# A change to a kernel

A Trainium2 kernel in Tile. Each change is traced through the code before it is run; then its result is given, and at the end why.

## The inputs

From the reference program:

~~~python
kernel_name = 'mk_seq_postln_d1_jaxref_r4_40f791'
~~~

The reference program's inputs, by name, type and shape:

~~~text
L0_attn_hidden_states: float32 [16, 512, 256]
L0_attn_Wq: float32 [256, 256]
L0_attn_bq: float32 [256]
L0_attn_Wk: float32 [256, 256]
L0_attn_bk: float32 [256]
L0_attn_Wv: float32 [256, 256]
L0_attn_bv: float32 [256]
L0_attn_Wo: float32 [256, 256]
L0_attn_bo: float32 [256]
L0_ffn_w_gate: float32 [704, 256]
L0_ffn_w_up: float32 [704, 256]
L0_ffn_w_down: float32 [256, 704]
~~~

## The kernel

This version passes the check below. Lines that stand in the diff are not repeated here, as marked.

~~~python
from contextlib import ExitStack
import concourse.bass as bass
import concourse.tile as tile
from concourse import mybir
from concourse.masks import make_identity
from concourse._compat import with_exitstack
# ... lines 7 to 19 stand in the diff
LN_EPS = 1e-5
HI_MASK = 0x7FFFF000
MAGIC = 1.5 * 2.0**22
# ... lines 23 to 34 stand in the diff
        return self.tile[key]
# ... lines 36 to 42 stand in the diff
    def __init__(self):
        self.ops = []
    def op(self, eng, us, due, fn, ins=(), outs=(), holds=(), table=None, port=None, name=""):
        o = Op()
        o.eng, o.us, o.fn, o.due, o.table, o.name = eng, us, fn, due, table, name
        o.port = eng == "POOL" if port is None else port
        o.preds, o.succs, o.new, o.bufs, o.end = set(), [], [], [], None
        ins = [x if isinstance(x, tuple) else (x, None) for x in ins]
        outs = [x if isinstance(x, tuple) else (x, None) for x in outs]
        for b, key in ins:
            for k, w in b.last.items():
                if key is None or k is None or k == key:
                    o.preds.add(w)
        for b, key in outs:
            if b not in o.new:
                o.new.append(b)
            for k, w in b.last.items():
                if key is None or k is None or k == key:
                    o.preds.add(w)
            for k, rs in b.reads.items():
                if key is None or k is None or k == key:
                    o.preds.update(rs)
        for b, key in ins:
            b.reads.setdefault(key, []).append(o)
        for b, key in outs:
            b.last[key] = o
            b.reads[key] = []
        for b in holds:
            if b not in o.new:
                o.new.append(b)
        for b in {id(b): b for b in [b for b, _ in ins + outs] + list(holds)}.values():
            b.users += 1
            o.bufs.append(b)
        o.preds.discard(o)
        for p in o.preds:
            p.succs.append(o)
        o.left = len(o.preds)
        o.at = len(self.ops)
        self.ops.append(o)
        return o
    def order(self):
        free, tables, rings, out = {}, {}, {}, []
        port = 0.0
        ready = {}
        for o in self.ops:
            if o.left == 0:
                ready.setdefault(o.eng, []).append(o)
        ends = {}
        def start(o, at):
            if o.port:
                at = max(at, port)
            for p in o.preds:
                at = max(at, p.end + (LAG if p.eng != o.eng else 0.0))
            taken = {}
            for b in o.new:
                if id(b) in ends:
                    continue
                key = id(b.args[0]), b.tag
                ring, n = rings.setdefault(key, []), taken.get(key, 0)
                taken[key] = n + 1
                if len(ring) + n >= b.bufs:
                    left, end = ends[id(ring[n - b.bufs])]
                    if left:
                        return None
                    at = max(at, end + LAG)
            return at
        while len(out) < len(self.ops):
            best = None
            for eng, ops in ready.items():
                at = free.get(eng, 0.0)
                c = [(t, o) for o in ops if (t := start(o, at)) is not None]
                if not c:
                    continue
                first = min(t for t, _ in c)
                t, o = min(((t, o) for t, o in c if t <= first + 0.02), key=lambda x: (x[1].due, x[1].at))
                if best is None or t < best[0]:
                    best = t, o
            assert best is not None, "no operation can start"
            t, o = best
            us = o.us
            if o.table and tables.get(o.eng) != o.table:
                us += 1.3 if o.eng in tables else 0.0
                tables[o.eng] = o.table
            o.start, o.end = t, t + us
            free[o.eng] = o.end
            if o.port:
                port = o.end
            ready[o.eng].remove(o)
            for b in o.new:
                if id(b) not in ends:
                    rings[id(b.args[0]), b.tag].append(b)
            for b in o.bufs:
                left, end = ends.get(id(b), (b.users, 0.0))
                ends[id(b)] = left - 1, max(end, o.end)
            for s in o.succs:
                s.left -= 1
                if s.left == 0:
                    ready.setdefault(s.eng, []).append(s)
            out.append(o)
        return out
def t_pe(n):
    return 2 * (n / 1200.0 + 0.002)
def t_dve(n):
    return 0.065 + n / 960.0
def t_act(n):
    return 0.06 + n / 1200.0
def t_ts(n):
    return 0.065 + n / 1920.0
def t_pool(n):
    return 0.04 + n / 525.0
@with_exitstack
def tile_favor_fp4_block(
    ctx: ExitStack,
    tc: tile.TileContext,
    hidden: bass.AP,
    Wq: bass.AP,
    bq: bass.AP,
    Wk: bass.AP,
    bk: bass.AP,
    Wv: bass.AP,
    bv: bass.AP,
    Wo: bass.AP,
    bo: bass.AP,
    w_gate: bass.AP,
    w_up: bass.AP,
    w_down: bass.AP,
    out: bass.AP,
):
    nc = tc.nc
    B, L, D = hidden.shape
    FF = w_gate.shape[0]
    TPB = L // P
    PPB = TPB // 2
    NP = B * PPB
    DC = D // P
# ... lines 178 to 198 stand in the diff
        return ap.unsqueeze(2).to_broadcast([ap.shape[0], ap.shape[1], n])
    def twice(ap):
# ... lines 201 to 206 stand in the diff
    def load_x(b, due):
        x = buf([TPB, D], "x", 4, f"x_{b}")
        op("SP", 0.1, due, lambda: nc.sync.dma_start(x.tile, hidden[b].rearrange("(t p) d -> p t d", p=P)),
           outs=[x])
        op(f"DMA:x{b}" if b < 4 else "DMA", (6.0, 9.0, 16.0, 18.0, 3.5)[min(b, 4)], due, lambda: None, outs=[x])
        if b == 1:
            op("SP", 0.1, due, load_wo)
        xs[b] = x
    w_qkv = const.tile([P, DC, D3], F32, name="w_qkv")
    b_qkv = const.tile([P, D3], F32, name="b_qkv")
    w_o = const.tile([P, DC, D], F32, name="w_o")
    b_o = const.tile([P, D], F32, name="b_o")
    ident = const.tile([P, P], F32, name="ident")
    neg_half = const.tile([P, 2], F32, name="neg_half")
    eps2 = const.tile([P, 2], F32, name="eps2")
    tiny = const.tile([P, FF // BLK], F32, name="tiny")
# ... lines 223 to 234 stand in the diff
            self.users, self.last, self.reads = 0, {}, {}
    def loaded(name, at):
# ... lines 237 to 248 stand in the diff
                b.make()
            o.fn()
            o.fn = lambda: None
        for i, (w, bias) in enumerate(((Wq, bq), (Wk, bk), (Wv, bv))):
            nc.scalar.dma_start(w_qkv[:, :, i * D : (i + 1) * D], w.rearrange("(c p) n -> p c n", p=P))
            nc.sync.dma_start(b_qkv[:, i * D : (i + 1) * D], bias.partition_broadcast(P))
        for i, w in enumerate((w_gate, w_up)):
            nc.scalar.dma_start(
                gu_raw[:, i * NR : (i + 1) * NR, :], w[: NR * P].rearrange("(c p) k -> p c k", p=P)
            )
            nc.sync.dma_start(gu_raw[i * TR : (i + 1) * TR, 2 * NR, :], w[NR * P :])
        nc.scalar.dma_start(dn_raw, w_down.rearrange("(c p) k -> p c k", p=P))
    def load_wo():
        nc.sync.dma_start(w_o, Wo.rearrange("(c p) n -> p c n", p=P))
        nc.sync.dma_start(b_o, bo.partition_broadcast(P))
    def fill():
        make_identity(nc, ident)
        nc.gpsimd.memset(neg_half, -0.5)
        nc.gpsimd.memset(eps2, LN_EPS)
        nc.gpsimd.memset(tiny, -1e-12 * UP)
        nc.gpsimd.memset(magic[:, 0:1], MAGIC / 2.0)
        nc.gpsimd.memset(magic[:, 1:2], -MAGIC / 2.0)
        nc.gpsimd.memset(magic[:, 2:3], MAGIC_U)
        nc.gpsimd.memset(mask, 1.0)
        nc.gpsimd.affine_select(
            out=mask, in_=mask, compare_op=ALU.is_ge, fill=0.0,
            base=0, pattern=[[-HD, P // HD], [0, HD]], channel_multiplier=1,
        )
        nc.gpsimd.affine_select(
# ... lines 278 to 318 stand in the diff
        tt, gt, act = nc.vector.tensor_tensor, nc.gpsimd.tensor_tensor, nc.scalar.activation
        stt = nc.vector.scalar_tensor_tensor
# ... lines 321 to 333 stand in the diff
        op("DVE", d, due, lambda: tt(x(), x(), m(), ALU.add), ins=[M], outs=[X], port=True)
        op("ACT", a, due, lambda: act(x(), x(), AF.Abs), outs=[X])
        op("DVE", d, due, lambda: tt(w(), x(), w(), ALU.is_gt), ins=[X], outs=[pw])
        op("DVE", d, due, lambda: stt(m(), w(), 31.5, m(), ALU.add, ALU.mult), ins=[pw], outs=[M])
# ... lines 338 to 345 stand in the diff
                pt = psum("pt", f"pwT{i}{c}")
# ... lines 347 to 415 stand in the diff
        st = buf([2, 6], "st", 2, f"st_{name}")
        def stats():
            for u in range(2):
                nc.vector.bn_stats(st[:, u, :], r[:, u, :])
        def spread():
            for u in range(2):
                nc.vector.bn_aggr(mv[:, u, :], st[:, u, :])
            nc.vector.scalar_tensor_tensor(ve.tile, mv[:, :, 1], 1.0, eps2, ALU.mult, ALU.add)
        op("DVE", 0.67, due, stats, ins=[r], outs=[st])
        op("DVE", 0.35, due, spread, ins=[st], outs=[mv, ve], port=True)
        op("POOL", 0.7, due, lambda: nc.gpsimd.tensor_tensor(rstd.tile, ve.tile, neg_half, ALU.pow),
           ins=[ve], outs=[rstd])
        op("DVE", 0.08, due, lambda: nc.vector.scalar_tensor_tensor(
            nb.tile, mv[:, :, 0], -1.0, rstd.tile, ALU.mult, ALU.mult), ins=[mv, rstd], outs=[nb], port=True)
        def apply():
            for u in range(2):
                nc.scalar.activation(
                    dst[:, u, :], r[:, u, :], AF.Identity, bias=nb[:, u : u + 1], scale=rstd[:, u : u + 1]
                )
        op("ACT", 1.0, due, apply, ins=[r, nb, rstd], outs=[dst])
    qks, vs, Ms = {}, {}, {}
    def project(b, p, due):
        n = f"{b}_{p}"
        if p == 0:
            qks[b] = buf([TPB, D2], "qk", 2, f"qk_{b}")
            vs[b] = buf([TPB, D], "v", 2, f"v_{b}")
        x, qk, v = xs[b], qks[b], vs[b]
        xT = transposed(
            lambda: [x[:, 2 * p + u, c * P : (c + 1) * P] for u in range(2) for c in range(DC)],
            "xT", f"xT_{n}", due, [x],
        )
        for u in range(2):
            t = 2 * p + u
            pqk = psum("pm", f"pqk_{n}_{u}")
            for c in range(DC):
                op("PE", t_pe(D2), due, lambda c=c, u=u, pqk=pqk: nc.tensor.matmul(
                    pqk.tile, xT[:, 2 * u + c, :], w_qkv[:, c, :D2], start=c == 0, stop=c == DC - 1
                ), ins=[xT, wqkv_in], outs=[pqk], holds=[qk])
            op("DVE", t_dve(D2), due, lambda t=t, pqk=pqk: nc.vector.tensor_tensor(
                qk[:, t, :], pqk.tile, b_qkv[:, :D2], ALU.add), ins=[pqk], outs=[(qk, t)])
        pv = psum("pm", f"pv_{n}")
        def mm_v():
            for u in range(2):
                for c in range(DC):
                    nc.tensor.matmul(
                        pv[:, u * D : (u + 1) * D], xT[:, 2 * u + c, :], w_qkv[:, c, D2:],
                        start=c == 0, stop=c == DC - 1,
                    )
        op("PE", 2 * DC * t_pe(D), due, mm_v, ins=[xT, wqkv_in], outs=[pv], holds=[v])
        op("DVE", t_dve(2 * D), due, lambda: nc.vector.tensor_tensor(
            v[:, 2 * p : 2 * p + 2, :], pu(pv.tile), twice(b_qkv[:, D2:]), ALU.add
        ), ins=[pv], outs=[(v, p)])
        G = 2 * 2 * H
        mx = buf([G], "mx", 3, f"mx_{n}")
        qk3 = lambda: qk[:, 2 * p : 2 * p + 2, :].rearrange("p u (g e) -> p (u g) e", e=HD)
        op("DVE", t_dve(2 * D2), due, lambda: nc.vector.tensor_reduce(mx.tile, qk3(), AX.X, ALU.max),
           ins=[(qk, 2 * p), (qk, 2 * p + 1)], outs=[mx])
        for u in range(2):
            g = slice(u * 2 * H, (u + 1) * 2 * H)
            op("POOL", t_pool(D2), due, lambda g=g: nc.gpsimd.tensor_tensor(
                qk3()[:, g, :], qk3()[:, g, :], bcast(mx[:, g], HD), ALU.subtract
            ), ins=[mx], outs=[(qk, 2 * p + u)])
    def features(b, due):
        qk = qks[b]
        G = TPB * 2 * H
        s = buf([G], "fs", 2, f"fs_{b}")
        r = buf([G], "fr", 2, f"fr_{b}")
        flat = lambda: qk.tile.rearrange("p t d -> p (t d)")
        op("ACT", t_act(TPB * D2), due, lambda: nc.scalar.activation(flat(), flat(), AF.Exp),
           outs=[qk], table="exp", name="exp")
        op("DVE", t_dve(TPB * D2), due, lambda: nc.vector.tensor_reduce(
            s.tile, flat().rearrange("p (g e) -> p g e", e=HD), AX.X, ALU.add), ins=[qk], outs=[s])
        def recip():
            s3 = s.tile.rearrange("p (t j g) -> p t j g", t=TPB, j=2)
            nc.vector.tensor_scalar(
                s3[:, :, 0, :], s3[:, :, 0, :], 1.0 + FAVOR_EPS, FAVOR_EPS * FAVOR_EPS, ALU.mult, ALU.add
            )
            nc.vector.tensor_scalar(s3[:, :, 1, :], s3[:, :, 1, :], FAVOR_EPS, None, ALU.add)
            nc.vector.reciprocal(r.tile, s.tile)
        op("DVE", 1.2, due, recip, outs=[s, r], port=True)
        for t in range(TPB):
            def scale(t=t):
                f3 = qk[:, t, :].rearrange("p (g e) -> p g e", e=HD)
                nc.gpsimd.tensor_tensor(f3, f3, bcast(r[:, t * 2 * H : (t + 1) * 2 * H], HD), ALU.mult)
            op("POOL", t_pool(D2), due, scale, ins=[r], outs=[(qk, t)])
    def key_values(b, due):
        qk, v = qks[b], vs[b]
        pkv = psum("pm", f"pkv_{b}")
        def mm_kv():
            for c in range(DC):
                cols = slice(c * P, (c + 1) * P)
                for t in range(TPB):
                    nc.tensor.matmul(
                        pkv[:, cols], v[:, t, cols], qk[:, t, D + c * P : D + (c + 1) * P],
                        start=t == 0, stop=t == TPB - 1,
                    )
        kvT = buf([DC, P], "kvT", 2, f"kvT_{b}")
        op("PE", DC * TPB * t_pe(P), due, mm_kv, ins=[qk, v], outs=[pkv], holds=[kvT], name="kv")
        op("DVE", t_dve(DC * P), due, lambda: nc.vector.tensor_tensor(
            kvT.tile, pkv[:, : DC * P].rearrange("p (c k) -> p c k", c=DC), twice(mask2), ALU.mult
        ), ins=[pkv], outs=[kvT])
        pm = psum("pm", f"pM_{b}")
        def mm_M():
            for c in range(DC):
                nc.tensor.matmul(
                    pm[:, c * D : (c + 1) * D], kvT[:, c, :], w_o[:, c, :], start=True, stop=True
                )
        M = buf([DC, D], "M", 2, f"M_{b}")
        op("PE", DC * t_pe(D), due, mm_M, ins=[kvT, wo_in], outs=[pm], holds=[M])
        op("ACT", t_act(DC * D), due, lambda: nc.scalar.copy(
            M.tile.rearrange("p c d -> p (c d)"), pm.tile), ins=[pm], outs=[M])
        Ms[b] = M
    st = {}
    def attend(b, p, due):
        i = b * PPB + p
        two = slice(2 * p, 2 * p + 2)
        x, qk, M = xs[b], qks[b], Ms[b]
        qT = transposed(
            lambda: [qk[:, 2 * p + u, c * P : (c + 1) * P] for u in range(2) for c in range(DC)],
            "qT", f"qT_{i}", due, [(qk, 2 * p), (qk, 2 * p + 1)],
        )
        xb = buf([2, D], "xb", 2, f"xb_{i}")
        op("POOL", 1.4, due, lambda: nc.gpsimd.tensor_tensor(xb.tile, x[:, two, :], twice(b_o), ALU.add),
           ins=[x, wo_in], outs=[xb])
        pa = psum("pm", f"pa_{i}")
        def mm_a():
            for u in range(2):
                for c in range(DC):
                    nc.tensor.matmul(
# ... lines 545 to 551 stand in the diff
        x1 = buf([2, D], "x1", 2 * LEAD + 4, f"x1_{i}")
        norm(r, x1, f"a{i}", due)
# ... lines 554 to 599 stand in the diff
                        ), ins=[xqT, wguT_b[c]], outs=[ps_], holds=[h, sq], name="gate_up")
                g = buf([F2], "g", 3, f"g_{i}_{u}_{k}")
                op("ACT", t_act(F2), due, lambda g=g, pg=pg: nc.scalar.activation(
# ... lines 603 to 643 stand in the diff
    for b in range(B):
        d = due_at(PPB * b)
        load_x(b, d - 6 * PAIR)
        for p in range(PPB):
            project(b, p, d + (p - 3) * PAIR)
        features(b, d - PAIR)
        key_values(b, d - 0.8 * PAIR)
# ... lines 651 to 668 stand in the diff
        for o in plan.order():
            for b in o.new:
                b.make()
            o.fn()
_INS = [
    "L0_attn_hidden_states",
    "L0_attn_Wq",
    "L0_attn_bq",
    "L0_attn_Wk",
    "L0_attn_bk",
    "L0_attn_Wv",
    "L0_attn_bv",
    "L0_attn_Wo",
    "L0_attn_bo",
    "L0_ffn_w_gate",
    "L0_ffn_w_up",
    "L0_ffn_w_down",
]
_OUTS = [((16, 512, 256), "float32")]
def kernel(**inputs):
    import numpy as _np
    import concourse.bacc as _bacc
    import concourse.tile as _tile
    from concourse import mybir as _mybir
    from concourse.bass_utils import run_bass_kernel_spmd as _run
    nc = _bacc.Bacc("TRN2", target_bir_lowering=False, num_devices=1)
    arrays, args = {}, []
    for name in _INS:
        a = _np.ascontiguousarray(inputs[name])
        arrays[f"in_{name}_dram"] = a
        args.append(nc.dram_tensor(f"in_{name}_dram", a.shape, _mybir.dt.from_np(a.dtype), kind="ExternalInput").ap())
    for i, (shape, dtype) in enumerate(_OUTS):
        dt = _mybir.dt.from_np(_np.dtype(dtype))
        args.append(nc.dram_tensor(f"out_{i}_dram", shape, dt, kind="ExternalOutput").ap())
    with _tile.TileContext(nc) as tc:
        tile_favor_fp4_block(tc, *args)
    r = _run(nc, [arrays], core_ids=[0])
    got = tuple(r.results[0][f"out_{i}_dram"] for i in range(len(_OUTS)))
    return got[0]
~~~

## The check

Each version is built for the chip and then run in the instruction-level simulator with its race detector on. The run must end, and the outputs must be finite and agree with the reference within bounds. A version can fail by a data race, a semaphore race, a deadlock, NaN or inf, wrong values, a read of memory that it has not written, or a refusal by the build. The simulator fills memory that was never written with NaN and refuses most reads of bytes that still belong to an earlier tile. Tile gives a tile its slot at its first write; tiles of one tag take their slots in the order in which the code first writes them, while other ready work may be reordered; a deadlock over slots is found when the kernel is built. The race detector takes semaphore waits and drains, with what follows from them, as order. Queue order serves between TensorE's matmuls and transposes, except in the row-tile case below; on another engine it does not order a compute instruction's write after an earlier compute instruction's read, whatever the distance. It also counts as data races, when nothing orders them, two engines on one PSUM bank and 32-partition quadrant, reads included; two matmuls from different row tiles of one tiling mode into one bank and quadrant; and two Pool instructions in which different Q7 cores both read or both write the same 16 partitions, the cores being counted from each operand's start partition. A wait on an engine's compute instruction covers its earlier compute instructions. Most reads of SBUF or PSUM bytes last written under another tensor's name are refused, padding included.

## Change 1, to the kernel above

~~~diff
--- before.py
+++ after.py
@@ -7,13 +7,14 @@
 F32 = mybir.dt.float32
 I32 = mybir.dt.int32
 U16 = mybir.dt.uint16
+BF16 = mybir.dt.bfloat16
 AF = mybir.ActivationFunctionType
 ALU = mybir.AluOpType
 AX = mybir.AxisListType
 P = 128
 HD = 16
 BLK = 16
-LEAD = 5
+LEAD = 3
 LAG = 0.3
 PAIR = 25.0
 FAVOR_EPS = 1e-6
@@ -23,12 +24,13 @@
 MG_MUL = 2.0**22 / 6.0
 MG_ADD = 2.0**22 * 4.0 / 3.0
 TIE = 1.0 - 2.0**-21
-BIG, UP = 2.0**126, 2.0**46
+BIG, UP = 2.0**126, 2.0**80
 MAGIC_U = 1.5 * 2.0**29
 UNTIE = 1.0 + 2.0**-17
 class Buf:
-    def __init__(self, pool, shape, tag, bufs, name):
+    def __init__(self, pool, shape, tag, bufs, name, dtype=F32):
         self.args = pool, shape, name
+        self.dtype = dtype
         self.tag, self.bufs, self.tile = tag, bufs, None
         self.users, self.last, self.reads = 0, {}, {}
     def __getitem__(self, key):
@@ -36,7 +38,7 @@
     def make(self):
         if self.tile is None:
             pool, shape, name = self.args
-            self.tile = pool.tile(shape, F32, tag=self.tag, name=name, bufs=self.bufs)
+            self.tile = pool.tile(shape, self.dtype, tag=self.tag, name=name, bufs=self.bufs)
 class Op:
     __slots__ = ("eng", "us", "fn", "due", "preds", "succs", "left", "bufs", "new", "start", "end", "table", "port", "name", "at")
 class Plan:
@@ -178,21 +180,25 @@
     H = D // HD
     D2, D3 = 2 * D, 3 * D
     F2 = FF // 2
-    NA, CA, NB, CB = 4, 128, 2, 96
-    assert NA * CA + NB * CB == FF and L % (2 * P) == 0 and DC == 2
-    CHUNKS = [(i * CA, CA) for i in range(NA)] + [(NA * CA + i * CB, CB) for i in range(NB)]
+    assert L % (2 * P) == 0 and DC == 2
     NR = FF // P
     TR = FF - NR * P
     assert 2 * TR == P
     NW = 2 * NR + 1
+    FX = FF + TR
+    NG = 2 * NR + 1
     const = ctx.enter_context(tc.tile_pool(name="const", bufs=1))
     sb = ctx.enter_context(tc.tile_pool(name="sb", bufs=2))
     ps = ctx.enter_context(tc.tile_pool(name="ps", bufs=2, space=bass.MemoryType.PSUM))
-    NFF = 8
+    dr = ctx.enter_context(tc.tile_pool(name="dr", bufs=2, space=bass.MemoryType.DRAM))
+    NFF = 6
     plan = Plan()
     op = plan.op
-    def buf(shape, tag, bufs, name):
-        return Buf(sb, [P] + list(shape), tag, bufs, name)
+    def buf(shape, tag, bufs, name, dtype=F32):
+        return Buf(sb, [P] + list(shape), tag, bufs, name, dtype)
+    def dma(name, us, due, fn, ins=(), outs=()):
+        op("SP", 0.4, due, fn, ins=ins, outs=outs)
+        op("DMA:" + name, us, due, lambda: None, ins=ins, outs=outs)
     def psum(tag, name):
         return Buf(ps, [P, 4, P] if tag == "pt" else [P, 512], tag, {"pt": 2, "pg": 4, "pm": 2}[tag], name)
     def bcast(ap, n):
@@ -201,6 +207,8 @@
         return ap.unsqueeze(1).to_broadcast([ap.shape[0], 2, ap.shape[1]])
     def upper(ap):
         return ap.bitcast(U16).rearrange("p (n t) -> p n t", t=2)[:, :, 1]
+    def lower(ap):
+        return ap.bitcast(U16).rearrange("p (n t) -> p n t", t=2)[:, :, 0]
     def pu(ap):
         return ap.rearrange("p (u d) -> p u d", u=2)
     xs = {}
@@ -223,12 +231,16 @@
     magic = const.tile([P, 3], F32, name="magic")
     mask = const.tile([P, P // HD, HD], F32, name="mask")
     mask2 = mask.rearrange("p g d -> p (g d)")
-    w_guT = const.tile([P, DC, 2 * FF], F32, name="w_guT")
-    w_dT = const.tile([P, len(CHUNKS), D], F32, name="w_dT")
-    gu_raw = const.tile([P, NW, D], F32, name="wgu")
-    dn_raw = const.tile([P, DC, FF], F32, name="wdn")
-    gu = gu_raw.rearrange("p c k -> p (c k)")
-    dn = dn_raw.rearrange("p c k -> p (c k)")
+    w_guT = const.tile([P, DC, 2 * FX], F32, name="w_guT")
+    w_dT = const.tile([P, NR + 1, D], F32, name="w_dT")
+    def big(name):
+        return buf([2, NG * P], "big", 2, name)
+    assert NW * D == 2 * NG * P and DC * FF == NG * P
+    gu_b, dn_b = big("wgu"), big("wdn")
+    gu_flat = lambda: gu_b.tile.rearrange("p a b -> p (a b)")
+    gu_rows = lambda: gu_flat().rearrange("p (c k) -> p c k", k=D)
+    dn_flat = lambda: dn_b[:, 0, :]
+    dn_rows = lambda: dn_flat().rearrange("p (c k) -> p c k", k=FF)
     class Fixed(Buf):
         def __init__(self, name):
             self.tag, self.bufs, self.tile, self.args = name, 1, True, (None, None, name)
@@ -237,12 +249,16 @@
         b = Fixed(name)
         op("DMA:" + name, at, 0.0, lambda: None, outs=[b])
         return b
-    wqkv_in, wo_in, wgu_in, wdn_in = (
-        loaded(n, t) for n, t in (("wqkv", 7.0), ("wo", 14.0), ("wgu", 13.0), ("wdn", 16.0))
-    )
+    wqkv_in, wo_in = (loaded(n, t) for n, t in (("wqkv", 7.0), ("wo", 14.0)))
+    NGU, NDN = NW * D // F2, DC * FF // F2
+    op("DMA:wgu", 13.0, 0.0, lambda: None, outs=[(gu_b, k) for k in range(NGU)])
+    op("DMA:wdn", 16.0, 0.0, lambda: None, outs=[(dn_b, k) for k in range(NDN)])
     wguT_b = [Fixed(f"wguT{i}") for i in range(2)]
     wdT_b = Fixed("wdT")
     def load_all():
+        gu_b.make()
+        dn_b.make()
+        gu_raw, dn_raw = gu_rows(), dn_rows()
         head = [o for o in plan.ops if o.eng == "SP"][:1]
         for o in head:
             for b in o.new:
@@ -278,41 +294,39 @@
             out=mask, in_=mask, compare_op=ALU.is_ge, fill=0.0,
             base=HD - 1, pattern=[[HD, P // HD], [0, HD]], channel_multiplier=-1,
         )
-    def weight_scales(src, src_b, name, due):
-        n = src.shape[1]
+    def weight_scales(src, src_b, n, at, name, due):
         nb = n // BLK
-        amax, scale, hi, lo, inv = (
-            const.tile([P, nb], F32, name=t + name) for t in ("wam", "wsc", "whi", "wlo", "win")
-        )
-        sc_b = Fixed("scales" + name)
+        part = lambda i: dn_b[:, 1, at + i * nb : at + (i + 1) * nb]
+        sc_b = dn_b, "s" + name
         fast = 0.065 + nb / 960.0
         op("DVE", t_dve(n), due, lambda: nc.vector.tensor_reduce(
-            amax, src.rearrange("p (g e) -> p g e", e=BLK), AX.X, ALU.max,
+            part(0), src().rearrange("p (g e) -> p g e", e=BLK), AX.X, ALU.max,
             apply_absolute_value=True,
-        ), ins=[src_b], outs=[sc_b])
-        def split(v):
+        ), ins=[(src_b, k) for k in range(n // F2)], outs=[sc_b])
+        def split(v, hi, lo):
             nc.vector.tensor_scalar(hi.bitcast(I32), v.bitcast(I32), HI_MASK, None, ALU.bitwise_and)
             nc.vector.tensor_tensor(lo, v, hi, ALU.subtract)
         def rest():
+            amax, scale, hi, lo, inv = (part(i) for i in range(5))
             nc.vector.tensor_scalar(scale, amax, 1.0 / 6.0, None, ALU.mult)
-            split(scale)
+            split(scale, hi, lo)
             nc.vector.scalar_tensor_tensor(amax, hi, -6.0, amax, ALU.mult, ALU.add)
             nc.vector.scalar_tensor_tensor(amax, lo, -6.0, amax, ALU.mult, ALU.add)
             nc.vector.scalar_tensor_tensor(scale, amax, 1.0 / 6.0, scale, ALU.mult, ALU.add)
             nc.vector.tensor_scalar(scale, scale, 1e-12, None, ALU.max)
-            split(scale)
+            split(scale, hi, lo)
             nc.vector.reciprocal(inv, scale)
             nc.vector.tensor_scalar(scale, scale, -1.0 / 32.0, None, ALU.mult)
         op("DVE", 10 * fast + 0.0063 * nb, due, rest, outs=[sc_b], port=True)
-        return (scale, hi, lo, inv), sc_b
+        return lambda i: part(i + 1), sc_b
     def fp4_exact(src, src_b, scales, sc_b, k, name, due):
         at = k * F2
         def of(i):
-            return bcast(scales[i][:, at // BLK : (at + F2) // BLK], BLK)
+            return bcast(scales(i)[:, at // BLK : (at + F2) // BLK], BLK)
         def b3(ap):
             return ap.rearrange("p (g e) -> p g e", e=BLK)
-        s = src[:, at : at + F2]
-        s3 = b3(s)
+        s = lambda: src()[:, at : at + F2]
+        s3 = lambda: b3(s())
         xm, pr = (buf([FF], "ff", NFF, f"{t}_{name}{k}") for t in ("wxm", "wpr"))
         pw = psum("pg", f"pw_{name}{k}")
         d, g, a = t_dve(F2), t_pool(F2), t_act(F2)
@@ -321,13 +335,13 @@
         X, M = (xm, "x"), (xm, "m")
         x, m = (lambda: xm[:, :F2]), (lambda: xm[:, F2:])
         p, w = (lambda: pr[:, :F2]), (lambda: pw[:, :F2])
-        op("DVE", d, due, lambda: tt(b3(x()), s3, of(3), ALU.mult),
+        op("DVE", d, due, lambda: tt(b3(x()), s3(), of(3), ALU.mult),
            ins=[(src_b, k), sc_b], outs=[X], holds=[pr, pw], port=True)
         op("ACT", a, due, lambda: act(p(), x(), AF.Identity, bias=magic[:, 0:1]), ins=[X], outs=[pr])
         op("ACT", a, due, lambda: act(m(), p(), AF.Identity, bias=magic[:, 1:2]), ins=[pr], outs=[M])
         op("POOL", g, due, lambda: gt(b3(p()), b3(m()), of(1), ALU.mult), ins=[M], outs=[pr])
         op("ACT", a, due, lambda: act(w(), m(), AF.Abs), ins=[M], outs=[pw])
-        op("DVE", d, due, lambda: tt(x(), s, p(), ALU.subtract), ins=[pr], outs=[X], port=True)
+        op("DVE", d, due, lambda: tt(x(), s(), p(), ALU.subtract), ins=[pr], outs=[X], port=True)
         op("POOL", g, due, lambda: gt(b3(p()), b3(m()), of(2), ALU.mult), ins=[M], outs=[pr])
         op("DVE", d, due, lambda: tt(x(), x(), p(), ALU.subtract), ins=[pr], outs=[X], port=True)
         op("POOL", g, due, lambda: gt(b3(x()), b3(x()), of(3), ALU.mult), outs=[X])
@@ -338,8 +352,10 @@
         op("ACT", a, due, lambda: act(w(), m(), AF.Square, scale=(MG_MUL / 32.0) ** 0.5), ins=[M], outs=[pw])
         op("DVE", d, due, lambda: stt(m(), w(), 32.0 * MG_ADD, m(), ALU.add, ALU.add), ins=[pw], outs=[M])
         op("DVE", d, due, lambda: stt(m(), w(), 32.0 * MG_ADD, m(), ALU.add, ALU.subtract), ins=[pw], outs=[M])
-        op("POOL", g, due, lambda: gt(s3, b3(m()), of(0), ALU.mult), ins=[M, sc_b], outs=[(src_b, k)])
-    def transpose_gate_up(src_b, due):
+        op("POOL", g, due, lambda: gt(s3(), b3(m()), of(0), ALU.mult), ins=[M, sc_b], outs=[(src_b, k)])
+    def evict(dst, src):
+        nc.scalar.activation(dst, src, AF.Identity, scale=BIG / UP)
+    def transpose_gate_up(due):
         for c in range(DC):
             cols = slice(c * P, (c + 1) * P)
             for i in range(3):
@@ -347,69 +363,84 @@
                 rows = [i * NR + j for j in range(4)] if i < 2 else [NR - 1, 2 * NR - 1, 2 * NR]
                 def tr(pt=pt, rows=rows, cols=cols):
                     for j, r in enumerate(rows):
-                        nc.tensor.transpose(pt[:, j, :], gu_raw[:, r, cols], ident)
+                        nc.tensor.transpose(pt[:, j, :], gu_rows()[:, r, cols], ident)
                 def copy(pt=pt, i=i, c=c):
                     if i < 2:
-                        nc.scalar.copy(
-                            w_guT[:, c, i * FF : i * FF + 4 * P], pt.tile.rearrange("p a b -> p (a b)")
-                        )
+                        at = i * FX + TR
+                        evict(w_guT[:, c, at : at + 4 * P], pt.tile.rearrange("p a b -> p (a b)"))
                         return
                     for i in range(2):
-                        nc.scalar.copy(w_guT[:, c, i * FF + 4 * P : i * FF + NR * P], pt[:, i, :])
-                        nc.scalar.copy(
-                            w_guT[:, c, i * FF + NR * P : (i + 1) * FF], pt[:, 2, i * TR : (i + 1) * TR]
+                        at = i * FX + TR
+                        evict(w_guT[:, c, at + 4 * P : at + NR * P], pt[:, i, :])
+                        for at in (i * FX, i * FX + FF):
+                            evict(w_guT[:, c, at : at + TR], pt[:, 2, i * TR : (i + 1) * TR])
+                op("PE", len(rows) * t_pe(P) / 2, due, tr, ins=[gu_b], outs=[pt])
+                op("ACT", t_act(4 * P) + 0.6 * (i == 2), due, copy, ins=[pt], outs=[(wguT_b[c], i)])
+    def transpose_down(due):
+        tail = buf([DC, 2, TR], "tail", 1, "wtail")
+        def double():
+            for a in range(2):
+                nc.scalar.copy(tail[:, :, a, :], dn_rows()[:, :, NR * P :])
+        op("ACT", 0.5, due, double, ins=[(dn_b, k) for k in range(NDN)], outs=[tail])
+        for f in range(0, NR + 1, 2):
+            pt = psum("pt", f"pwdT{f}")
+            def tr(f=f, pt=pt):
+                for j in range(2):
+                    for c in range(DC):
+                        src = (
+                            dn_rows()[:, c, (f + j) * P : (f + j + 1) * P] if f + j < NR
+                            else tail[:, c].rearrange("p a b -> p (a b)")
                         )
-                op("PE", len(rows) * t_pe(P) / 2, due, tr, ins=[src_b], outs=[pt])
-                op("ACT", t_act(4 * P), due, copy, ins=[pt], outs=[(wguT_b[c], i)])
-    def transpose_down(src_b, due):
-        for f in range(0, len(CHUNKS), 2):
-            size = CHUNKS[f][1]
-            pt = psum("pt", f"pwdT{f}")
-            def tr(f=f, size=size, pt=pt):
-                for j in range(2):
-                    start = CHUNKS[f + j][0]
-                    for c in range(DC):
-                        nc.tensor.transpose(
-                            pt[:size, 2 * j + c, :], dn_raw[:, c, start : start + size], ident
-                        )
-            op("PE", 2 * t_pe(P), due, tr, ins=[src_b], outs=[pt])
-            op("ACT", t_act(4 * P), due, lambda f=f, size=size, pt=pt: nc.scalar.copy(
-                w_dT[:size, f : f + 2, :].rearrange("p f n -> p (f n)"),
-                pt[:size].rearrange("p a b -> p (a b)"),
+                        nc.tensor.transpose(pt[:, 2 * j + c, :], src, ident)
+            op("PE", 2 * t_pe(P), due, tr, ins=[(dn_b, k) for k in range(NDN)] + [tail] * (f + 2 > NR),
+               outs=[pt])
+            op("ACT", t_act(4 * P), due, lambda f=f, pt=pt: evict(
+                w_dT[:, f : f + 2, :].rearrange("p f n -> p (f n)"), pt.tile.rearrange("p a b -> p (a b)")
             ), ins=[pt], outs=[(wdT_b, f)])
-    def transposed(srcs, tag, name, due, src_ins, bufs=2, scale=1.0):
+    def transposed(srcs, tag, name, due, src_ins, bufs=2):
         pt = psum("pt", f"p{name}")
         dst = buf([4, P], tag, bufs, name)
         def tr():
             for j, s in enumerate(srcs()):
                 nc.tensor.transpose(pt[:, j, :], s, ident)
         op("PE", 2 * t_pe(P), due, tr, ins=src_ins, outs=[pt], holds=[dst], name=name)
-        op("ACT", t_act(4 * P), due, lambda: nc.scalar.activation(
-            dst.tile, pt.tile, AF.Identity, scale=scale), ins=[pt], outs=[dst])
+        op("ACT", t_act(4 * P), due, lambda: nc.scalar.copy(dst.tile, pt.tile), ins=[pt], outs=[dst])
         return dst
-    def fp4(h, sq, n, tag, name, due):
+    def codes(src, xn, sq, dst, key, n, scales, at, name, due):
+        (src, src_b), (xn, xn_b), (sq, sq_b) = src, xn, sq
+        amax, nscale, inv = scales
         nb = n // BLK
-        def b3(b):
-            return b.tile.rearrange("p (g e) -> p g e", e=BLK)
-        amax, nscale, inv = (buf([nb], t + tag, 2, f"{t}_{name}") for t in ("am", "ns", "iv"))
-        xn = h
+        g = slice(at // BLK, at // BLK + nb)
+        def b3(ap):
+            return ap.rearrange("p (g e) -> p g e", e=BLK)
         op("DVE", t_dve(n), due, lambda: nc.vector.tensor_reduce(
-            amax.tile, b3(h), AX.X, ALU.max, apply_absolute_value=True), ins=[h], outs=[amax])
+            amax[:, g], b3(src()), AX.X, ALU.max, apply_absolute_value=True), ins=[src_b], outs=[(amax, key)])
         def scale():
             nc.vector.scalar_tensor_tensor(
-                nscale.tile, amax.tile, -UP / 6.0, tiny[:, :nb], ALU.mult, ALU.min
+                nscale[:, g], amax[:, g], -UP / 6.0, tiny[:, :nb], ALU.mult, ALU.min
             )
-            nc.vector.reciprocal(inv.tile, nscale.tile)
-        op("DVE", 0.18 + 0.0073 * nb, due, scale, ins=[amax], outs=[nscale, inv], port=True)
+            nc.vector.reciprocal(inv[:, g], nscale[:, g])
+        op("DVE", 0.18 + 0.0073 * nb, due, scale, ins=[(amax, key)], outs=[(nscale, key), (inv, key)], port=True)
         op("DVE", t_dve(n), due, lambda: nc.vector.scalar_tensor_tensor(
-            b3(xn), b3(h), TIE * UP / BIG, bcast(inv.tile, BLK), ALU.mult, ALU.mult), ins=[h, inv], outs=[xn], port=True)
+            b3(xn()), b3(src()), TIE * UP / BIG, bcast(inv[:, g], BLK), ALU.mult, ALU.mult),
+           ins=[src_b, (inv, key)], outs=[xn_b], port=True)
         op("ACT", t_act(n), due, lambda: nc.scalar.activation(
-            sq.tile, upper(xn.tile), AF.Identity, bias=magic[:, 2:3], scale=UNTIE), ins=[xn], outs=[sq])
+            sq(), upper(xn()), AF.Identity, bias=magic[:, 2:3], scale=UNTIE), ins=[xn_b], outs=[sq_b])
         op("DVE", t_ts(n), due, lambda: nc.vector.tensor_scalar(
-            xn.tile.bitcast(I32), sq.tile.bitcast(I32), 22, None, ALU.logical_shift_left), ins=[sq], outs=[xn], port=True)
-        op("POOL", t_pool(n), due, lambda: nc.gpsimd.tensor_tensor(
-            b3(xn), b3(xn), bcast(nscale.tile, BLK), ALU.mult), ins=[nscale], outs=[xn])
-        return xn
+            dst[:, at : at + n], lower(sq()), 6, None, ALU.logical_shift_left), ins=[sq_b],
+           outs=[(dst, key)], port=True)
+    def spread_scales(nscale, nb, dst, tag, name, due):
+        pt = psum("pt", f"ps{name}")
+        sT = buf([P], "sT" + tag, 2, f"sT_{name}")
+        op("PE", t_pe(P) / 2, due, lambda: nc.tensor.transpose(pt[:nb, 0, :], nscale[:, :nb], ident),
+           ins=[nscale], outs=[pt], holds=[sT])
+        op("ACT", t_act(P) + 0.05, due, lambda: nc.scalar.copy(sT[:nb, :], pt[:nb, 0, :]), ins=[pt], outs=[sT])
+        d = Buf(dr, [nb, BLK, P], "d" + tag, 3, f"d_{name}")
+        dma(f"w{name}", 2.0 + nb * 0.03, due, lambda: nc.sync.dma_start(
+            d.tile, sT[:nb, :].unsqueeze(1).to_broadcast([nb, BLK, P])), ins=[sT], outs=[d])
+        into, dst_b = dst
+        dma(f"r{name}", 2.0 + nb * 0.03, due, lambda: nc.sync.dma_start(
+            into(), d.tile.rearrange("(g b) e t -> (b e) g t", b=P // BLK)), ins=[d], outs=[dst_b])
     def norm(r, dst, name, due):
         mv, rstd, nb, ve = (buf(s, t, 3, f"{t}_{name}") for t, s in (
             ("mv", [2, 2]), ("rstd", [2]), ("nb", [2]), ("ve", [2])))
@@ -545,7 +576,7 @@
                         pu(pa.tile)[:, u, :], qT[:, 2 * u + c, :], M[:, c, :],
                         start=c == 0, stop=c == DC - 1,
                     )
-        r = buf([2, D], "r1", 3, f"r1_{i}")
+        r = buf([2, D], "r1", 2, f"r1_{i}")
         op("PE", 2 * DC * t_pe(D), due, mm_a, ins=[qT, M], outs=[pa], holds=[r, xb], name="attend")
         op("DVE", t_dve(2 * D), due, lambda: nc.vector.tensor_tensor(r.tile, pu(pa.tile), xb.tile, ALU.add),
            ins=[pa, xb], outs=[r])
@@ -554,46 +585,35 @@
         st[i] = {"x1": x1}
     def quantise(i, due):
         x1 = st[i]["x1"]
+        n = 2 * D
+        G = n // P
         flat = lambda b: b.tile.rearrange("p u d -> p (u d)")
-        nb = 2 * D // BLK
-        def b3(b):
-            return flat(b).rearrange("p (g e) -> p g e", e=BLK)
-        amax, nscale, inv = (buf([nb], t + "x", 2, f"{t}_x{i}") for t in ("am", "ns", "iv"))
-        xn = buf([2, D], "xq", 3, f"xq_{i}")
-        sq = buf([2, D], "sqx", 2, f"sqx_{i}")
-        n = 2 * D
-        op("DVE", t_dve(n), due, lambda: nc.vector.tensor_reduce(
-            amax.tile, b3(x1), AX.X, ALU.max, apply_absolute_value=True), ins=[x1], outs=[amax])
-        def scale():
-            nc.vector.scalar_tensor_tensor(
-                nscale.tile, amax.tile, -UP / 6.0, tiny[:, :nb], ALU.mult, ALU.min
-            )
-            nc.vector.reciprocal(inv.tile, nscale.tile)
-        op("DVE", 0.18 + 0.0073 * nb, due, scale, ins=[amax], outs=[nscale, inv], port=True)
-        op("DVE", t_dve(n), due, lambda: nc.vector.scalar_tensor_tensor(
-            b3(xn), b3(x1), TIE * UP / BIG, bcast(inv.tile, BLK), ALU.mult, ALU.mult), ins=[x1, inv], outs=[xn], port=True)
-        op("ACT", t_act(n), due, lambda: nc.scalar.activation(
-            flat(sq), upper(flat(xn)), AF.Identity, bias=magic[:, 2:3], scale=UNTIE), ins=[xn], outs=[sq])
-        op("DVE", t_ts(n), due, lambda: nc.vector.tensor_scalar(
-            flat(xn).bitcast(I32), flat(sq).bitcast(I32), 22, None, ALU.logical_shift_left), ins=[sq], outs=[xn], port=True)
-        op("POOL", t_pool(n), due, lambda: nc.gpsimd.tensor_tensor(
-            b3(xn), b3(xn), bcast(nscale.tile, BLK), ALU.mult), ins=[nscale], outs=[xn])
-        st[i]["xq"] = xn
+        scales = tuple(buf([n // BLK], t + "x", 2, f"{t}_x{i}") for t in ("am", "ns", "iv"))
+        xn, sq = (buf([2, D], "xq", 3, f"{t}_{i}") for t in ("xn", "sqx"))
+        xc = buf([n], "xc", 2, f"xc_{i}", U16)
+        codes((lambda: flat(x1), x1), (lambda: flat(xn), xn), (lambda: flat(sq), sq), xc, 0, n, scales, 0,
+              f"x{i}", due)
+        xcT = buf([G, P], "xcT", 2, f"xcT_{i}", BF16)
+        dma(f"xT{i}", 3.5, due, lambda: nc.sync.dma_start_transpose(xcT.tile, xc.tile.bitcast(BF16)),
+            ins=[xc], outs=[xcT])
+        xs_ = buf([G, P], "xs", 2, f"xs_{i}")
+        spread_scales(scales[1], n // BLK, (lambda: xs_.tile, xs_), "x", f"x{i}", due)
+        xqT = buf([G, P], "xqT", 2, f"xqT_{i}")
+        op("POOL", t_pool(n), due, lambda: nc.gpsimd.tensor_tensor(xqT.tile, xcT.tile, xs_.tile, ALU.mult),
+           ins=[xcT, xs_], outs=[xqT])
+        st[i]["xqT"] = xqT
     def gate_up(i, due):
         s = st[i]
-        xq = s["xq"]
-        xqT = transposed(
-            lambda: [xq[:, u, c * P : (c + 1) * P] for u in range(2) for c in range(DC)],
-            "xqT", f"xqT_{i}", due, [xq], scale=BIG / UP,
-        )
-        s["h"] = []
+        xqT = s["xqT"]
+        scales = tuple(buf([2 * FF // BLK], t + "h", 2, f"{t}_h{i}") for t in ("am", "ns", "iv"))
+        hc = buf([2 * FF], "hc", 2, f"hc_{i}", U16)
         for u in range(2):
             h, sq = (buf([FF], "ff", NFF, f"{t}_{i}_{u}") for t in ("h", "sq"))
             for k in range(2):
                 pg, pu_ = psum("pg", f"pg_{i}_{u}_{k}"), psum("pg", f"pu_{i}_{u}_{k}")
-                for ps_, off in ((pg, 0), (pu_, FF)):
+                for ps_, off in ((pg, 0), (pu_, FX)):
                     for c in range(DC):
-                        lo = off + k * F2
+                        lo = off + (1 - u) * TR + k * F2
                         op("PE", t_pe(F2), due + u * 0.2 * PAIR, lambda c=c, u=u, lo=lo, ps_=ps_: nc.tensor.matmul(
                             ps_[:, :F2], xqT[:, 2 * u + c, :], w_guT[:, c, lo : lo + F2],
                             start=c == 0, stop=c == DC - 1,
@@ -603,41 +623,42 @@
                     g.tile, pg[:, :F2], AF.Silu), ins=[pg], outs=[g], table="silu")
                 op("DVE", t_dve(F2), due, lambda g=g, h=h, pu_=pu_, k=k: nc.vector.tensor_tensor(
                     h[:, k * F2 : (k + 1) * F2], pu_[:, :F2], g.tile, ALU.mult), ins=[pu_, g], outs=[(h, k)])
-            s["h"].append(fp4(h, sq, FF, "h", f"h{i}_{u}", due + (0.3 + 0.2 * u) * PAIR))
+            of = lambda b: (lambda: b.tile, b)
+            codes(of(h), of(h), of(sq), hc, u, FF, scales, u * FF, f"h{i}_{u}", due + (0.3 + 0.2 * u) * PAIR)
+        d = due + 0.5 * PAIR
+        hcT = buf([NG, P], "hcT", 2, f"hcT_{i}", BF16)
+        dma(f"hT{i}", 4.0, d, lambda: nc.sync.dma_start_transpose(hcT.tile, hc.tile.bitcast(BF16)),
+            ins=[hc], outs=[hcT])
+        both = big(f"hq_{i}")
+        part = lambda j: both[:, j, :].rearrange("p (g t) -> p g t", t=P)
+        spread_scales(scales[1], 2 * FF // BLK, (lambda: part(0), (both, "s")), "h", f"h{i}", d)
+        for j, gs in enumerate((slice(0, NR + 1), slice(NR + 1, NG))):
+            op("POOL", t_pool((gs.stop - gs.start) * P), d, lambda gs=gs: nc.gpsimd.tensor_tensor(
+                part(1)[:, gs, :], hcT[:, gs, :], part(0)[:, gs, :], ALU.mult
+            ), ins=[hcT, (both, "s")], outs=[(both, j)])
+        s["h"] = both, part
     def down(i, due):
         b, p = divmod(i, PPB)
         s = st.pop(i)
         x1 = s["x1"]
+        both, part = s["h"]
         pd = psum("pm", f"pd_{i}")
         r = buf([2, D], "r2", 2, f"r2_{i}")
         for u in range(2):
-            hq = s["h"][u]
-            hT = transposed(
-                lambda hq=hq: [hq[:, f * CA : (f + 1) * CA] for f in range(NA)],
-                "hqT", f"hqT_{i}_{u}", due, [hq], bufs=3, scale=BIG / UP,
-            )
-            pt = psum("pt", f"phTt_{i}_{u}")
-            tails = buf([NB, P], "hqTt", 3, f"hqTt_{i}_{u}")
-            def tr(hq=hq, pt=pt):
-                for f in range(NB):
-                    start = NA * CA + f * CB
-                    nc.tensor.transpose(pt[:CB, f, :], hq[:, start : start + CB], ident)
-            op("PE", t_pe(P), due, tr, ins=[hq], outs=[pt], holds=[tails])
-            op("ACT", t_act(NB * P), due, lambda pt=pt, tails=tails: nc.scalar.activation(
-                tails[:CB], pt[:CB, :NB, :], AF.Identity, scale=BIG / UP), ins=[pt], outs=[tails])
-            for f, (_, size) in enumerate(CHUNKS):
-                src = hT if f < NA else tails
-                op("PE", t_pe(D), due, lambda f=f, size=size, src=src, u=u: nc.tensor.matmul(
-                    pu(pd.tile)[:, u, :], src[:size, f if f < NA else f - NA, :], w_dT[:size, f, :],
-                    start=f == 0, stop=f == len(CHUNKS) - 1,
-                ), ins=[src, wdT_b], outs=[pd], holds=[r], name="down")
+            for f in range(NR + 1):
+                rows = slice(0, P) if f < NR else slice(u * TR, (u + 1) * TR)
+                g = NR if f == NR else f + u * (NR + 1)
+                op("PE", t_pe(D), due, lambda f=f, g=g, rows=rows, u=u: nc.tensor.matmul(
+                    pu(pd.tile)[:, u, :], part(1)[rows, g, :], w_dT[rows, f, :],
+                    start=f == 0, stop=f == NR,
+                ), ins=[(both, 0), (both, u), wdT_b], outs=[pd], holds=[r], name="down")
         y = buf([2, D], "y", 2, f"y_{i}")
         op("DVE", t_dve(2 * D), due, lambda: nc.vector.tensor_tensor(r.tile, pu(pd.tile), x1.tile, ALU.add),
            ins=[pd, x1], outs=[r])
         norm(r, y, f"d{i}", due)
-        op("SP", 0.1, due, lambda: nc.sync.dma_start(
+        dma(f"y{i}", 2.5, due, lambda: nc.sync.dma_start(
             out[b, 2 * p * P : 2 * (p + 1) * P, :].rearrange("(u p) d -> p u d", p=P), y.tile
-        ), ins=[y], name="store")
+        ), ins=[y])
     def due_at(j):
         return (j - PPB * LEAD) * PAIR
     T0 = 0.0
@@ -651,18 +672,18 @@
         for p in range(PPB):
             attend(b, p, d + (p - 0.5) * PAIR)
     wdue = due_at(5)
-    gus, gus_b = weight_scales(gu, wgu_in, "g", wdue)
-    for k in range(NW * D // F2):
-        fp4_exact(gu, wgu_in, gus, gus_b, k, "g", wdue)
-    dns, dns_b = weight_scales(dn, wdn_in, "d", wdue)
-    for k in range(DC * FF // F2):
-        fp4_exact(dn, wdn_in, dns, dns_b, k, "d", wdue)
-    transpose_gate_up(wgu_in, wdue)
-    transpose_down(wdn_in, wdue)
+    gus, gus_b = weight_scales(gu_flat, gu_b, NGU * F2, 0, "g", wdue)
+    for k in range(NGU):
+        fp4_exact(gu_flat, gu_b, gus, gus_b, k, "g", wdue)
+    dns, dns_b = weight_scales(dn_flat, dn_b, NDN * F2, 5 * NGU * F2 // BLK, "d", wdue)
+    for k in range(NDN):
+        fp4_exact(dn_flat, dn_b, dns, dns_b, k, "d", wdue)
+    transpose_gate_up(wdue)
+    transpose_down(wdue)
     for i in range(NP):
-        quantise(i, i * PAIR - 0.4 * PAIR)
+        quantise(i, (i - 1.2) * PAIR)
         gate_up(i, i * PAIR)
-        down(i, (i + 0.7) * PAIR)
+        down(i, (i + 1.2) * PAIR)
     with tc.manual_schedule():
         load_all()
         fill()
~~~

### Trace

1. Hunks in order.
- Constants: `BF16`; `LEAD` 5→3 (ring "x1" 14→10); `UP` 2^46→2^80.
- `Buf`, `make`, `buf`: a dtype argument.
- `FX`, `NG`, DRAM pool `dr`, `NFF` 8→6, helper `dma`, view `lower`.
- `w_guT` widens to 2·FX, `w_dT` has NR+1 slabs; raw weights move to tag "big" (bufs 2).
- `weight_scales`: scales live in `dn_b[:, 1, ...]`.
- `fp4_exact`: lazy views.
- `evict`, `transpose_gate_up`, `transpose_down` (tile "tail"): new layouts.
- `codes`: U16 codes; `spread_scales`: "pt", "sT", DRAM bounce.
- "r1" bufs 2.
- `quantise`, `gate_up`: DMA transposes, "xc", "xcT", "xs", "xqT", "hc", "hcT", "big".
- `down`: new matmul operands into "pm".
- Schedule dues.

2. Numbers. FF = 4·128+2·96 = 704, NR = 5, TR = 64, NW = NG = 11, FX = 768, F2 = 352, NP = 32. Asserts: 11·256 = 2816 = 2·11·128; 2·704 = 1408 = 11·128. NGU = 8, NDN = 4.

3. Weight scales. Gate/up: nb = 176, five parts end at 880. Down: at = 880, nb = 88, end 1320 ≤ 1408. Columns 1320..1407 of `dn_b[:, 1]` are never read. `part(i + 1)` gives scale, hi, lo, inv, the old tuple order. `dn_rows()` covers `dn_b[:, 0, :]`, filled by the load in `load_all`, after `dn_b.make()`.

4. Layout of `w_guT`. Per half: tail at 0..63, features 0..511 at 64..575, 512..639 at 576..703, tail again at 704..767; all 768 columns are written. For u=0, lo = 64 + k·352: features 0..703 in order. For u=1, lo = k·352: tail, then 0..639; 64 is four whole blocks of 16. `hc` columns: u=0 main 0..639, u=0 tail 640..703, u=1 tail 704..767, u=1 main 768..1407. If group g of `hcT` holds columns 128g..128g+127, group 5 has the u=0 tail on partitions 0..63 and the u=1 tail on 64..127, and groups 6..10 are u=1 main, matching `g = f + u * (NR + 1)`. Slab 5 of `w_dT` is the transposed `tail[:, c]`, the tail twice, so both halves carry it. Indices agree.

5. Does the new code path keep the values? Old: `sq` bits shifted left 22 as fp32, keeping the low 10 bits at the top. New: low 16 bits shifted left 6 into U16, read as bf16, the upper half of that same fp32; the Trainium skill, "DVE: scalar operands, raw-bit mode, write accounting and state across instructions", says uint16 is zero-extended and the low 16 bits written back. `xn` = src·(TIE·UP/BIG)·inv with inv ∝ 1/UP, so UP cancels; TIE·2^-46 is a normal number. The code is q·2^-126 in size; times nscale (∝ 2^80) gives 2^-46·xq; weights carry `BIG / UP` = 2^46 through `evict`; the product is unscaled in both gate/up and down. The smallest code (0.5·2^-126) is a bf16 subnormal read by Pool; how Pool converts it, the Trainium skill does not say, so this stays open.

6. Scale spreading. x: nb = 32, `d` is [32,16,128], "(g b) e t -> (b e) g t" with b = 8 gives [128,4,128]; partition 16b+e of group g gets block 8g+b, the block of column 128g+16b+e. h: nb = 88, [128,11,128]. `nscale[:, :88]` is written under keys 0 and 1 (blocks 0..43, 44..87) before the unkeyed read. The source broadcast is on a source, outer dim the partitions. The DMA transposes are 2-byte, into SBUF, both from `nc.sync`, one stream. `both`: part(0) and part(1) are disjoint, written before read.

7. Slots of "big". `gu_b`, `dn_b` take both; hq_0 needs `gu_b` released (last user `transpose_gate_up`), hq_1 needs `dn_b` (last user `transpose_down`). Neither depends on an hq. The planner's ring follows first-write order: if `gu_b` precedes `dn_b` there (13.0 and 16.0 both start at 0.0, SP aside), it agrees with `load_all`. "xq" holds xn and sq in three slots, "ff" two per u in six: enough for each op.

8. SBUF per partition, bytes. Const: w_qkv 6144, b_qkv 3072, w_o 2048, b_o 1024, ident 512, mask 512, w_guT 12288, w_dT 6144, small about 300: 32044. Pool: x 16384, big 22528, qk 16384, v 8192, xT, qT, kvT (2048), M, xb, r1, r2, y: 7·4096+2048 = 30720, x1 20480, xq 6144, xc 2048, xcT 2048, xs 4096, xqT 4096, sT 2048, hc 5632, hcT 5632, ff 16896, g 4224, tail 1024, scales 2880, small about 2500: 173956. Sum about 206000, against about 208 KiB = 212992; margin near 6.8 KiB. PSUM stays 2+4+2 banks.

9. `down`, TensorE neighbours. `pd` is [128,512] fp32, one bank; u=0 writes columns 0..255, u=1 columns 256..511, all 128 partitions. Issue list: u=0, f=0..4, K=128 on groups 0..4; f=5, `rows = slice(0, 64)`, K=64, row tile at 0. Then u=1, f=0..4, K=128, groups 6..10, start at f=0 (the u=0 group is finished, only bits are cleared); f=5, `slice(64, 128)`, K=64, row tile at 64. So two matmuls with 64-row operands, from different row tiles, write the same bank and all four quadrants. The old code used K=96 from partition 0, one row tile only.

10. Is anything ordering those two? The planner's `outs=[pd]` only fixes program order; both run on the PE queue. The Trainium skill, "PSUM — Partial Sum Buffer", states that different row tiles may not access one bank together and software must synchronise them. The check grants queue order on TensorE except across row tiles, and counts this pair: same tiling mode, different row tiles, one bank and quadrant. Five full-array matmuls stand between them. Each is queue-ordered with its neighbours, but the check names as order waits and drains with what follows from them. Could a wait of the u=1 matmuls cover the u=0 tail? They wait on the Pool write `(both, 1)`, which follows `hcT` and the spread DMA, not the down matmuls of this pair; `part(1)` group 5 comes from `(both, 0)`. No printed line makes PE wait on its own u=0 f=5 matmul, and no reader of `pd` stands between: the DVE add comes after both. Tile gives two TensorE writes queue order only. The pair is unordered by any semaphore, first at i=0 and again for every i to 31.

11. Weighing. Indices, scales, slots and space close. The row-tile pair in `pd` occurs on every schedule. What could rescue it is the detector chaining queue order through the five K=128 matmuls, which the stated rule does not promise. Earlier possibilities are a build refusal of the 3-D `dma_start_transpose` or the U16 shift, which no printed line shows; wrong values from subnormal codes would come later. The forecast is a PSUM bank race in `down`.

Verdict before the run: it fails with a data race (chance of passing: 40 in 100).

### Result

The version failed with a data race.

~~~text
PsumBankConflict: PSUM bank conflict (core 0): PE WRITE(pd_0_1547) and the earlier PE WRITE(pd_0_1547) both use PSUM bank 3, partitions 0-31, and nothing orders them: the earlier instruction is PE instruction #374 and engine PE is only synchronized with PE instructions through #360. PSUM collision: two Tensor Engine matmuls from different row tiles (stationary operands at SBUF partitions 0 and 64, tiling mode 64x128) write the same PSUM bank quadrant (partitions 0-127 and 0-127) without ordering. The PE array runs different row tiles of one tiling mode concurrently; on trn2 this is NRT error 1004 (PSUM_COLLISION) at 4 or more fp32 columns per matmul and silently wrong sums at 1-2 columns.
Prior Instruction I-1566 :  PE Matmult out=[dt.float32@pd_0_1547_set:[[512, 128], [1, 256]]] in=[dt.float32@w_dT_77_set+1280:[[1536, 64], [1, 256]], dt.float32@hq_0_1476_set+2048:[[2816, 64], [1, 128]]] start_tensor_calc=False stop_tensor_calc=True tile_size=(64, 128) tile_position=(0, 0) 
Current Instruction I-1584 :  PE Matmult out=[dt.float32@pd_0_1547_set+256:[[512, 128], [1, 256]]] in=[dt.float32@w_dT_77_set+99584:[[1536, 64], [1, 256]], dt.float32@hq_0_1476_set+182272:[[2816, 64], [1, 128]]] start_tensor_calc=False stop_tensor_calc=True tile_size=(64, 128) tile_position=(64, 0)  update:S[PE_49]+=12
~~~

## Trying a fix

Steps 9 and 10 found it: I-1566 is the `f == NR` matmul of u=0 (row tile 0) and I-1584 that of u=1 (row tile 64), both into bank 3 through `pd_0`, with PE synchronized only through #360, before #374. The fix tried here gives each u its own bank and its own evacuation.

~~~diff
--- before.py
+++ after.py
@@ -643,17 +643,17 @@
         x1 = s["x1"]
         both, part = s["h"]
-        pd = psum("pm", f"pd_{i}")
         r = buf([2, D], "r2", 2, f"r2_{i}")
         for u in range(2):
+            pd = psum("pm", f"pd_{i}_{u}")
             for f in range(NR + 1):
                 rows = slice(0, P) if f < NR else slice(u * TR, (u + 1) * TR)
                 g = NR if f == NR else f + u * (NR + 1)
-                op("PE", t_pe(D), due, lambda f=f, g=g, rows=rows, u=u: nc.tensor.matmul(
-                    pu(pd.tile)[:, u, :], part(1)[rows, g, :], w_dT[rows, f, :],
+                op("PE", t_pe(D), due, lambda f=f, g=g, rows=rows, pd=pd: nc.tensor.matmul(
+                    pd[:, :D], part(1)[rows, g, :], w_dT[rows, f, :],
                     start=f == 0, stop=f == NR,
                 ), ins=[(both, 0), (both, u), wdT_b], outs=[pd], holds=[r], name="down")
+            op("DVE", t_dve(D), due, lambda u=u, pd=pd: nc.vector.tensor_tensor(
+                r[:, u, :], pd[:, :D], x1[:, u, :], ALU.add), ins=[pd, x1], outs=[(r, u)])
         y = buf([2, D], "y", 2, f"y_{i}")
-        op("DVE", t_dve(2 * D), due, lambda: nc.vector.tensor_tensor(r.tile, pu(pd.tile), x1.tile, ALU.add),
-           ins=[pd, x1], outs=[r])
         norm(r, y, f"d{i}", due)
         dma(f"y{i}", 2.5, due, lambda: nc.sync.dma_start(
~~~

Each `pd` tile now gets tail matmuls of one row tile. Reuse of its slot waits for the DVE add, which waited for the last matmul, so later row tiles follow in order. PSUM stays at 2+4+2 banks and SBUF is unchanged. The two "pm" slots are shared by more tiles, but each is evacuated alone, so no circular wait appears. The altered plan order and the bf16 subnormal codes, never yet compared with the reference, are the remaining risks. Chance of passing: 77 in 100.

The patched version passed the check.

The run confirms that one bank and one DVE add per token tile satisfy the check, and that the altered plan builds and agrees with the reference; it was not run on a chip. This cures the fault: each `pd` tile now takes the 64-row matmul of one row tile only, besides its K=128 matmuls, and the slot's next use waits for the DVE add. It gives up the single 512-column add, and a pair's `down` now takes two "pm" tiles. No other printed matmul slices its rows this way.

## Why change 1 failed

The rule comes from the message and from the Trainium skill, "PSUM — Partial Sum Buffer": different row tiles may not access one bank together, and software must order them. Before the change every `down` matmul started at partition 0 (`src[:size, ...]`), so one row tile was used.

On a chip an overlap raises error 1004. Five full-array matmuls stand between the two in program order, and whether they could overlap is not run.

The trace in hindsight. The forecast was right, by the right cause; steps 9 and 10 decided it.

Step 8 has one false number: its pool term "small about 2500". The tags mx (768), fs and fr (1024 each) alone come to 2816, and st, mv, rstd, nb and ve bring it above 3000, so the margin is nearer 6 KiB than 6.8; the tiles still fit and the forecast does not rest on it.

Step 4 took the block layout of `dma_start_transpose` as an if, and step 6 relied on it; the passing run of the patched version bears it out. Step 7 left the ring order as an if too, but the printed `order` settles it: both DMA operations can start at 0.0, and a tie goes to the engine listed first, `DMA:wgu`. The first run shows that the build accepted both new instructions and that the K=128 matmuls do not order the pair for the check. The patched version keeps the subnormal codes that step 5 left open and passes in the simulator; the chip is not run.

To carry over. When a change slices matmul operands by partition so that they start at different row tiles, list every such matmul of one tiling mode that writes one PSUM bank and quadrant, and look for a semaphore wait or a drain, or an order that follows from one, between those of different row tiles. Disjoint columns and full-array matmuls in between do not count as order for the check.
